# A change to a kernel

A Trainium2 kernel in raw Bass for eight cores. Each change is traced through the code before it is run; then its result is given, and at the end why.

## The inputs

From the reference program:

~~~python
kernel_name = 'mk_recurrent_d1_jaxref_4096_94b1a7'
def setup_inputs(seed: int = 0):
    np.random.seed(seed)
    _w = jnp.asarray
    def _L0_attn_setup():
        import jax, jax.numpy as jnp
        import numpy as np
        N_HEADS = 32
        N_KV_HEADS = 16
        N_EMBD = 4096
        HEAD_DIM = N_EMBD // N_HEADS
        GROUPS = N_HEADS // N_KV_HEADS
        KV_DIM = N_KV_HEADS * HEAD_DIM
        SCALE = 1.0 / np.sqrt(np.float32(N_HEADS))
        key = jax.random.key(seed)
        ks = jax.random.split(key, 4)
        B, T, C = (1, 2048, N_EMBD)
        s = 1.0 / np.sqrt(np.float32(C))
        return {'x': jax.random.normal(ks[0], (B, T, C), dtype=jnp.float32), 'Wq': jax.random.normal(ks[1], (C, C), dtype=jnp.float32) * s, 'bq': jnp.zeros((C,), dtype=jnp.float32), 'Wk': jax.random.normal(ks[2], (KV_DIM, C), dtype=jnp.float32) * s, 'bk': jnp.zeros((KV_DIM,), dtype=jnp.float32), 'Wv': jax.random.normal(ks[3], (KV_DIM, C), dtype=jnp.float32) * s, 'bv': jnp.zeros((KV_DIM,), dtype=jnp.float32)}
    _L0_attn_in = _L0_attn_setup()
    def _L0_ffn_setup():
        import jax, jax.numpy as jnp
        import numpy as np
        R = 16
        ALPHA = 32
        SCALING = ALPHA / R
        E = 8
        TOP_K = 2
        key = jax.random.key(seed)
        ks = jax.random.split(key, 5)
        B, S, D = (4, 2048, 4096)
        x = jax.random.normal(ks[0], (B, S, D), dtype=jnp.float32)
        base_W = jax.random.normal(ks[1], (D, D), dtype=jnp.float32) * 0.02
        router_W = jax.random.normal(ks[2], (E, D), dtype=jnp.float32) * 0.02
        lora_A = jax.random.normal(ks[3], (E, D, R), dtype=jnp.float32) * 0.02
        lora_B = jax.random.normal(ks[4], (E, R, D), dtype=jnp.float32) * 0.02
        return {'x': x, 'base_W': base_W, 'router_W': router_W, 'lora_A': lora_A, 'lora_B': lora_B}
    _L0_ffn_in = _L0_ffn_setup()
    _d = {
        "L0_attn_x": _L0_attn_in["x"],
        "L0_attn_Wq": _L0_attn_in["Wq"],
        "L0_attn_bq": _L0_attn_in["bq"],
        "L0_attn_Wk": _L0_attn_in["Wk"],
        "L0_attn_bk": _L0_attn_in["bk"],
        "L0_attn_Wv": _L0_attn_in["Wv"],
        "L0_attn_bv": _L0_attn_in["bv"],
        "L0_ffn_base_W": _L0_ffn_in["base_W"],
        "L0_ffn_router_W": _L0_ffn_in["router_W"],
        "L0_ffn_lora_A": _L0_ffn_in["lora_A"],
        "L0_ffn_lora_B": _L0_ffn_in["lora_B"],
    }
    _x0 = _d["L0_attn_x"]
    _d["L0_attn_x"] = jax.random.normal(jax.random.fold_in(jax.random.key(seed), 1), (4, 2048, 4096), dtype=_x0.dtype)
    del _x0
    return _d
~~~

## The kernel

This version passes the check below.

~~~python
import numpy as np
import ml_dtypes
import concourse.bass as bass
import concourse.mybir as mybir
from concourse.bass_utils import run_bass_kernel_spmd
from contextlib import ExitStack
F32 = mybir.dt.float32
BF16 = mybir.dt.bfloat16
AF = mybir.ActivationFunctionType
ALU = mybir.AluOpType
AX = mybir.AxisListType
T = 2048
C = 4096
NCH = 32
NH = 8
SCALE = 1.0 / float(np.sqrt(np.float32(32)))
EPS = 1e-5
NEG = -1e30
G = 5
NHALF = NH * 48
NPT = 24
NPTT = 24
NT = 8
LAG = 8.0
LAST_LAG = 4.0
NF = NH * 16
NSTEP = NH * 32
THREE = NHALF - 18
def step_of(s):
    r = s % 32
    pair = r // 4
    return s // 32, pair if r % 2 else 15 - pair, (r // 2) % 2
def halves_of(s):
    i, qb, _ = step_of(s)
    r = s % 32
    first = 48 * i + r + (r + 1) // 2
    nk = 128 * (qb + 1)
    return [(first + h, k, min(nk, k + 1024)) for h, k in enumerate(range(0, nk, 1024))]
def step_of_half(n):
    r = n % 48
    return 32 * (n // 48) + (2 * (r // 3) + (1 if r % 3 == 2 else 0))
def slot_of(n):
    return n % 2 if n < THREE else (n - THREE + 2) % 3
def slot_before(n):
    return n - 2 if n < THREE else n - 3 if n > THREE else -1
def max_no(s):
    return sum(3 if len(halves_of(r)) == 2 else 1 for r in range(s + 1))
def ring_places(blocks):
    place, older, pos, owner = [], [], 0, [None] * blocks
    for n in range(NHALF):
        _, k0, k1 = next(h for h in halves_of(step_of_half(n)) if h[0] == n)
        w = (k1 - k0) // 128
        if pos + w > blocks:
            pos = 0
        place.append(pos)
        older.append(sorted({o for o in owner[pos:pos + w] if o is not None}))
        owner[pos:pos + w] = [n] * w
        pos += w
    return place, older
def base_row(f):
    return f // 16, (15 - f % 16 // 2) if f % 2 == 0 else f % 16 // 2
def base_no(i, m):
    return 16 * i + (2 * (15 - m) if m >= 8 else 2 * m + 1)
def ts_order(i):
    return (0, 1, 2, 3) if i == 0 else (3, 0, 2, 1)
def kvq_no(tile):
    kind, i, ts = tile[0:3]
    at = ts_order(i).index(ts)
    if i == 0:
        return 4 * at + {"K": 0, "V": 1, "Q": 2}[kind] + (tile[3] if kind == "Q" else 0)
    if kind == "Q":
        return 16 * i + 8 + 4 * (at // 2) + 2 * tile[3] + at % 2
    return 16 * i + {"K": at, "V": 4 + at}[kind]
def v_no(i, ts):
    return 4 * i + ts_order(i).index(ts)
def build_order():
    kvq = []
    for p in range(1, NH):
        tiles = [("K", p, ts) for ts in ts_order(p)] + [("V", p, ts) for ts in ts_order(p)]
        tiles += [("Q", p, ts, j) for pair in ((3, 0), (2, 1)) for j in range(2) for ts in pair]
        kvq += [(t, k) for t in tiles for k in range(4)]
    base_at = {}
    for f in range(NF):
        p = f % 16 // 2
        last = f >= NF - 16
        lead = 1 if last else (3 * p) // 7 + f % 2
        for k in range(2):
            at = max(0, 32 * (f // 16) + 4 * p + 2 * (f % 2) - lead + k * last)
            base_at.setdefault(at, []).append((("F",) + base_row(f), k))
    pt_older, ptt_older = ring_places(NPT)[1], ring_places(NPTT)[1]
    items, soon, late, put = [], [], [], set()
    clock, vector_free, scalar_free, exp_end = 0.0, 0.0, 0.0, {}
    def put_item(it):
        nonlocal clock
        if it[0] == "X" and it[2] == 0 and it[1] >= 4:
            put_needed(("O", it[1] - 4))
        items.append(it)
        put.add(it)
        if it[0] == "O":
            clock = max(clock, exp_end[halves_of(it[1])[-1][0]] + 3.0) + 0.06 * (step_of(it[1])[1] + 1)
        elif it[0] == "S":
            clock = max(clock, exp_end.get(slot_before(halves_of(it[1])[it[2]][0]), 0.0) + 0.2)
            clock += (halves_of(it[1])[it[2]][2] - halves_of(it[1])[it[2]][1]) / 2400.0
    def put_ready():
        soon.sort()
        while soon and soon[0][0] <= clock:
            put_item(soon.pop(0)[1])
    def put_needed(it):
        soon.sort()
        while it not in put:
            put_item(soon.pop([e[1][0] for e in soon].index(it[0]))[1])
    def put_piece(tile, k):
        nonlocal clock
        put_ready()
        if tile[0] == "F" and k == 0 and base_no(*tile[1:]) >= G:
            f = base_no(*tile[1:]) - G
            put_needed(("O", 32 * (f // 16) + 4 * (f % 16 // 2) + 2 + f % 2))
        put_item(("P", tile, k))
        clock += 1.75
        late[:] = [(c - 1, it) for c, it in late]
        while late and late[0][0] <= 0:
            put_item(late.pop(0)[1])
        if tile[0] == "V" and k == 3:
            late.append((1, ("VT", tile[1], tile[2])))
    def free_for(n):
        old = slot_before(n)
        steps = [step_of_half(q) for m in (pt_older[old] if old >= 0 else []) for q in ptt_older[m] + [m - NT]]
        for t in range(max(steps + [-1]) + 1):
            put_needed(("O", t))
        if old >= 0:
            t = step_of_half(old)
            put_needed(("X", t, old - halves_of(t)[0][0]))
    n = 8
    for tile, k in kvq[:n]:
        put_piece(tile, k)
    for i in range(NH):
        stop = min(64 * i + 46, len(kvq))
        weight = [1.0 + 0.2 * (step_of(s)[1] >= 8) for s in range(32 * i, 32 * i + 32)]
        if i == NH - 1:
            weight = [2.0] * 16 + [1.0] * 16
        base = sum(len(base_at.get(s, [])) for s in range(32 * i, 32 * i + 32))
        total, placed = stop - n + base, 0
        for s in range(32 * i, 32 * i + 32):
            pieces = list(base_at.get(s, []))
            target = round(total * sum(weight[:s % 32 + 1]) / sum(weight))
            i2, qb2, j2 = step_of(min(s + 2, NSTEP - 1))
            due = kvq.index((("Q", i2, qb2 // 4, j2), 3)) if i2 > 0 else 0
            while n < stop and (placed + len(pieces) < target or s % 32 == 31 or n <= due):
                pieces.append(kvq[n])
                n += 1
            placed += len(pieces)
            put_ready()
            for e in [e[1] for e in soon if e[1][0] == "S"]:
                put_needed(e)
            halves = halves_of(s)
            first = halves[0][0]
            free_for(first)
            put_item(("S", s, 0))
            at = clock
            if len(halves) == 2:
                free_for(first + 1)
                at = max(clock, exp_end.get(slot_before(first + 1), 0.0) + 0.3)
                soon.append((at, ("S", s, 1)))
                at += 0.1 + (halves[1][2] - halves[1][1]) / 2400.0
            keys = 128 * (step_of(s)[1] + 1)
            vector_free = max(vector_free + keys / 960.0 + 0.8, at + (halves[-1][2] - halves[-1][1]) / 960.0 + 0.8)
            scalar_free = max(scalar_free, vector_free)
            for h, (m, k0, k1) in enumerate(halves):
                soon.append((scalar_free - 0.2, ("X", s, h)))
                scalar_free += 0.3 + (k1 - k0) / 960.0
                exp_end[m] = scalar_free
            soon.append((scalar_free + (LAG if i < NH - 1 else LAST_LAG), ("O", s)))
            for tile, k in pieces:
                put_piece(tile, k)
    clock += 1000.0
    put_ready()
    return items
def count_order(items):
    ends, bank, prev, pieces = {}, {}, {}, 0
    last, holder = [-3, -2, 10 ** 6], [None, None, None]
    def begin(tile):
        b = last.index(min(last))
        if tile[0] == "F" and base_no(*tile[1:]) >= NF - 8:
            b = 2
        elif tile[0:3] == ("Q", NH - 1, 1):
            b = last.index(min(last[:2]))
        bank[tile], prev[tile] = b, holder[b]
        last[b], holder[b] = 10 ** 6, tile
    def end(tile):
        ends[tile] = pieces - 1
        last[bank[tile]] = ends[tile]
    for ts in range(4):
        for tile in [("K", 0, ts), ("V", 0, ts), ("Q", 0, ts, 0), ("Q", 0, ts, 1)]:
            begin(tile)
            pieces += 4
            end(tile)
    last[2] = -1
    for it in items:
        if it[0] == "P":
            if it[2] == 0:
                begin(it[1])
            pieces += 1
            if it[2] == (1 if it[1][0] == "F" else 3):
                end(it[1])
    return ends, bank, prev, holder[:2]
def build_program():
    nc = bass.Bass("TRN2", target_bir_lowering=False)
    xb = nc.dram_tensor("xb", [4, 128, NCH, 512], F32, kind="ExternalInput")
    wkqv = nc.dram_tensor("wkqv", [33, 128, 4096], F32, kind="ExternalInput")
    wf = nc.dram_tensor("wf", [NH, 128, 8192], F32, kind="ExternalInput")
    lBi = nc.dram_tensor("lBi", [NH, 128, 256], F32, kind="ExternalInput")
    rti = nc.dram_tensor("rti", [128, 256], F32, kind="ExternalInput")
    bqi = nc.dram_tensor("bqi", [128, 16], F32, kind="ExternalInput")
    bki = nc.dram_tensor("bki", [128, 8], F32, kind="ExternalInput")
    bvi = nc.dram_tensor("bvi", [128, 8], F32, kind="ExternalInput")
    idbi = nc.dram_tensor("idbi", [128, 128], BF16, kind="ExternalInput")
    idfi = nc.dram_tensor("idfi", [8, 8], F32, kind="ExternalInput")
    maski = nc.dram_tensor("maski", [128, 128], BF16, kind="ExternalInput")
    xsel = nc.dram_tensor("xsel", [NH, T, 256], F32, kind="ExternalInput")
    out = nc.dram_tensor("out", [NH, T, 256], F32, kind="ExternalOutput")
    ORDER = build_order()
    ENDS, BANK, PREV, LEFT = count_order(ORDER)
    with ExitStack() as stack:
        en = stack.enter_context
        xn = en(nc.sbuf_tensor("xn", [128, 4, NCH, 512], BF16))
        wr = [en(nc.sbuf_tensor("wr%d" % r, [128, 4096], BF16)) for r in range(2)]
        wfs = en(nc.sbuf_tensor("wfs", [128, 8192], BF16))
        kT = [en(nc.sbuf_tensor("kT%d" % r, [128, T], BF16)) for r in range(2)]
        vt = [en(nc.sbuf_tensor("vt%d" % r, [128, T], BF16)) for r in range(2)]
        qT = [en(nc.sbuf_tensor("qT%d" % j, [128, T], BF16)) for j in range(2)]
        pp = en(nc.sbuf_tensor("pp", [128, 128 * (NPT + NPTT)], BF16))
        midgT = en(nc.sbuf_tensor("midgT", [128, T], BF16))
        gt = en(nc.sbuf_tensor("gt", [128, G * 256], F32))
        vT = en(nc.sbuf_tensor("vT", [128, 512], BF16))
        lB = en(nc.sbuf_tensor("lB", [128, 256], BF16))
        idb = en(nc.sbuf_tensor("idb", [128, 128], BF16))
        ones = en(nc.sbuf_tensor("ones", [128, 32], BF16))
        idf = en(nc.sbuf_tensor("idf", [8, 8], F32))
        maskn = en(nc.sbuf_tensor("maskn", [128, 128], BF16))
        bq = en(nc.sbuf_tensor("bq", [128, 16], F32))
        bk = en(nc.sbuf_tensor("bk", [128, 8], F32))
        bv = en(nc.sbuf_tensor("bv", [128, 8], F32))
        konst = en(nc.sbuf_tensor("konst", [128, 1], F32))
        negm = en(nc.sbuf_tensor("negm", [128, 12], F32))
        rsum = en(nc.sbuf_tensor("rsum", [128, 12], F32))
        rcp = en(nc.sbuf_tensor("rcp", [128, 4], F32))
        PT, PT_OLD = ring_places(NPT)
        PTT, PTT_OLD = ring_places(NPTT)
        gslot = [gt[:, 256 * n:256 * (n + 1)] for n in range(G)]
        sqb = [pp[:, 0:2048].rearrange("p (c t) -> p c t", t=512),
               pp[:, 2048:4096].rearrange("p (c t) -> p c t", t=512)]
        p32 = [gt[:, 0:512], gt[:, 512:1024]]
        mean, rt = gt[:, 1024:1152], gt.bitcast(BF16)[:, 2304:2560]
        lA = [kT[1], vt[1]]
        m32, v32, r32 = midgT.bitcast(F32)[:, 512:1024], gt[:, 0:512], gt[:, 512:1024]
        rb, mb = midgT[:, 0:512], midgT[:, 512:1024]
        lgT = pp.bitcast(F32)[0:8, 0:2048]
        lgn, l0 = gt[:, 0:128], gt[:, 128:256]
        kp, ex = gt[:, 256:384], gt[:, 384:512]
        m1, m2 = gt[:, 512:528], gt[:, 528:544]
        te, iv = gt[:, 544:560], gt[:, 560:576]
        wrep, wbig = pp[:, 0:T], pp[:, T:2 * T]
        S = en(nc.psum_tensor("S", [128, 2048], F32))
        Ob = en(nc.psum_tensor("Ob", [128, 512], F32))
        pjs = en(nc.psum_tensor("pj", [128, 1536], F32))
        pj = [pjs[:, 512 * b:512 * b + 512] for b in range(3)]
        Tb = pj[2]
        Tb16 = pjs.bitcast(BF16)[:, 2048:3072]
        sums, sqs = S[:, 1024:1536], S[:, 1536:2048]
        sem = {}
        for n in (["const_in", "cast_in", "konst_set", "sq_done", "sq_used", "p32_v", "p32_s", "mean_mm",
                   "ln_row", "ln_act", "xn_op", "lg_mm", "lg_ev", "gate_v", "gate_s", "mid_mm", "mid_done",
                   "pj_mm", "kvq_free", "s_mm", "masked", "max_done", "exp_done", "t_mm", "t_ev", "o_mm",
                   "sum_done", "rcp_done", "o_ev", "th_done", "g_done", "lb_in", "v_in"] + ["t_in%d" % n for n in range(NT)]
                  + ["xin%d" % n for n in range(16)]
                  + ["wr%d_in%d" % (r, k) for r in range(2) for k in range(4)]
                  + ["wf_in0", "wf_in1", "la_in0", "la_in1"]
                  + ["preset%d" % n for n in range(8)]
                  + ["out_st%d" % n for n in range(G)]):
            sem[n] = en(nc.semaphore(n))
        def ring_no(tile):
            kind, i = tile[0], tile[1]
            if i == 0:
                return {"K": 0, "V": 1}[kind]
            return {"K": 4 * i - 2, "V": 4 * i - 1, "Q": 4 * i + (tile[3] if kind == "Q" else 0)}[kind]
        def ring_chunks(k):
            return [8 * m + 2 * k + c for m in range(4) for c in range(2)]
        def av_ready(n):
            return sem["t_in%d" % (n % NT)], 16 * (n // NT + 1)
        def probs(n, k0, k1):
            return pp[:, 128 * PT[n]:128 * PT[n] + k1 - k0]
        def probs_t(n, k0, k1):
            return pp[:, 128 * (NPT + PTT[n]):128 * (NPT + PTT[n]) + k1 - k0]
        def scores(n):
            return pjs[:, 0:1024] if slot_of(n) == 2 else S[:, 1024 * slot_of(n):1024 * slot_of(n) + 1024]
        def block(ts):
            return slice(512 * ts, 512 * ts + 512)
        def tensor_program(E):
            def wait_bank(old):
                if old is not None and old[0] == "F":
                    E.wait_ge(sem["g_done"], base_no(old[1], old[2]) + 2)
                elif old is not None:
                    E.wait_ge(sem["kvq_free"], kvq_no(old) + 1)
            def proj_piece(tile, k):
                ts, dst = tile[2], pj[BANK[tile]]
                if tile[0] == "Q" and tile[1] == 0:
                    w, n = wfs[:, 4096 * tile[3]:4096 * (tile[3] + 1)], 0
                    insem = sem["wf_in%d" % tile[3]]
                else:
                    n = ring_no(tile) // 2
                    w, insem = wr[ring_no(tile) % 2], sem["wr%d_in%d" % (ring_no(tile) % 2, k)]
                E.wait_ge(insem, 16 * (n + 1))
                if k == 0:
                    wait_bank(PREV[tile])
                chunks = ring_chunks(k) if tile[1] > 0 else range(8 * k, 8 * k + 8)
                for no, ch in enumerate(chunks):
                    if tile == ("K", 0, ts) and ch % 4 == 0:
                        E.wait_ge(sem["xn_op"], 16 * ts + 2 * (ch // 4) + 2)
                    m = nc.tensor.matmul(dst[:, :], w[:, 128 * ch:128 * ch + 128], xn[:, ts, ch, :],
                                         start=(k == 0 and no == 0), stop=(k == 3 and no == 7))
                m.then_inc(sem["pj_mm"], 1)
            def base_piece(tile, k):
                _, i, tb = tile
                dst = pj[BANK[tile]][:, 0:256]
                E.wait_ge(sem["wf_in%d" % k], 16 + 64 * (i + 1))
                if k == 0:
                    wait_bank(PREV[tile])
                for ch in range(16 * k, 16 * k + 16):
                    m = nc.tensor.matmul(dst, xn[:, tb // 4, ch, 128 * (tb % 4):128 * (tb % 4) + 128], wfs[:, 256 * ch:256 * ch + 256],
                                     start=(ch == 0), stop=False)
                if k == 1:
                    E.wait_ge(sem["lb_in"], 16 * (i + 1))
                    if i == 0 and tb == 15:
                        E.wait_ge(sem["mid_done"], 4)
                    m = nc.tensor.matmul(dst, midgT[:, 128 * tb:128 * tb + 128], lB[:, :], start=False, stop=True)
                m.then_inc(sem["pj_mm"], 1)
            def statistics(ts, e):
                n = 8 * ts + e
                if ts > 0 and e == 0:
                    E.wait_ge(sem["ln_row"], 6 * (ts - 1) + 3)
                E.wait_ge(sem["xin%d" % (4 * ts + e // 2)], 16)
                for c in range(4):
                    nc.tensor.matmul(sums[32 * c:32 * c + 32, :], ones[:, :], xn[:, ts, 4 * e + c, :],
                                     start=(e == 0), stop=(e == 7))
                E.wait_ge(sem["sq_done"], n + 1)
                for c in range(4):
                    m = nc.tensor.matmul(sqs[32 * c:32 * c + 32, :], ones[:, :], sqb[n % 2][:, c, :],
                                         start=(e == 0), stop=(e == 7))
                m.then_inc(sem["sq_used"], 1)
            def means(ts):
                E.wait_ge(sem["p32_v"], ts + 1)
                E.wait_ge(sem["p32_s"], ts + 1)
                nc.tensor.matmul(sums, mean, p32[0], start=True, stop=True)
                nc.tensor.matmul(sqs, mean, p32[1], start=True, stop=True).then_inc(sem["mean_mm"], 1)
            def low_rank(ts):
                if ts == 2:
                    E.wait_ge(sem["ln_row"], 6 * 3 + 3)
                for ch in range(NCH):
                    if ts == 0 and ch % 16 == 0:
                        E.wait_ge(sem["la_in%d" % (ch // 16)], 16)
                    w = lA[ch // 16][:, 128 * (ch % 16):128 * (ch % 16) + 128]
                    m = nc.tensor.matmul(S[:, block(ts)], w, xn[:, ts, ch, :], start=(ch == 0), stop=(ch == NCH - 1))
                m.then_inc(sem["mid_mm"], 1)
            E.wait_ge(sem["konst_set"], 3)
            for e in range(8):
                statistics(0, e)
            means(0)
            for ts in range(4):
                for n, tile in enumerate([("K", 0, ts), ("V", 0, ts)]):
                    for k in range(4):
                        proj_piece(tile, k)
                        if ts < 3:
                            statistics(ts + 1, 4 * n + k)
                    if tile == ("K", 0, 3):
                        E.wait_ge(sem["cast_in"], 16)
                        for ch in range(NCH):
                            for t4 in range(4):
                                m = nc.tensor.matmul(Ob[32 * t4:32 * t4 + 8, :], rt[:, 8 * ch:8 * ch + 8], xn[:, t4, ch, :],
                                                     start=(ch == 0), stop=(ch == NCH - 1))
                        m.then_inc(sem["lg_mm"], 1)
                if ts == 3:
                    E.wait_ge(sem["lg_ev"], 4)
                    E.wait_ge(sem["const_in"], 16 * 6)
                    for tc in range(16):
                        m = nc.tensor.transpose(Tb[:, 8 * tc:8 * tc + 8], lgT[:, 128 * tc:128 * tc + 128], idf[:, :])
                    m.then_inc(sem["t_mm"], 1)
                for k in range(4):
                    proj_piece(("Q", 0, ts, 0), k)
                    if k == 0 and ts < 3:
                        means(ts + 1)
                for k in range(4):
                    proj_piece(("Q", 0, ts, 1), k)
                if ts == 3:
                    for r in range(2):
                        E.wait_ge(sem["gate_v"], 10)
                        E.wait_ge(sem["t_ev"], r + 1)
                        for b in range(8):
                            tc = 8 * r + b
                            m = nc.tensor.transpose(Tb16[:, 128 * b:128 * b + 128], wrep[:, 128 * tc:128 * tc + 128], idb[:, :])
                        m.then_inc(sem["t_mm"], 1)
                low_rank(ts)
            E.wait_ge(sem["t_ev"], 3)
            for it in ORDER:
                if it[0] == "P":
                    if it[1][0] == "F":
                        base_piece(it[1], it[2])
                    else:
                        proj_piece(it[1], it[2])
                elif it[0] == "S":
                    s, h = it[1], it[2]
                    i, qb, j = step_of(s)
                    n, k0, k1 = halves_of(s)[h]
                    if h == 0:
                        E.wait_ge(sem["kvq_free"], max(kvq_no(("K", i, t)) for t in range(qb // 4 + 1)) + 1)
                        E.wait_ge(sem["kvq_free"], kvq_no(("Q", i, qb // 4, j)) + 1)
                    if n < 2:
                        E.wait_ge(sem["mid_done"], 4)
                    elif n == THREE:
                        for tile in LEFT:
                            wait_bank(tile)
                    else:
                        E.wait_ge(sem["exp_done"], slot_before(n) + 1)
                    slot = scores(n)
                    for k in range(k0, k1, 512):
                        e = min(k1, k + 512)
                        m = nc.tensor.matmul(slot[:, k - k0:e - k0], qT[j][:, 128 * qb:128 * qb + 128],
                                             kT[i % 2][:, k:e], start=True, stop=True)
                    m.then_inc(sem["s_mm"], 1)
                elif it[0] == "O":
                    s = it[1]
                    i, qb, j = step_of(s)
                    E.wait_ge(sem["v_in"], 16 * max(v_no(i, t) + 1 for t in range(qb // 4 + 1)))
                    if s > 0:
                        E.wait_ge(sem["o_ev"], s)
                    for n, k0, k1 in halves_of(s):
                        E.wait_ge(*av_ready(n))
                        for k in range(k0, k1, 128):
                            m = nc.tensor.matmul(Ob[:, 0:128],
                                                 probs_t(n, k0, k1)[:, k - k0:k - k0 + 128], vt[i % 2][:, k:k + 128],
                                                 start=(k == 0), stop=(k == 128 * qb))
                    m.then_inc(sem["o_mm"], 1)
        def vector_program(E):
            nc.vector.memset(konst[:, :], EPS).then_inc(sem["konst_set"], 1)
            nc.vector.memset(ones[:, :], 1.0).then_inc(sem["konst_set"], 1)
            nc.vector.memset(mean, 1.0 / (32 * C)).then_inc(sem["konst_set"], 1)
            for ts in range(4):
                r0 = 6 * ts
                E.wait_ge(sem["sq_used"], 8 * ts + 8)
                nc.vector.tensor_copy(p32[0], sums).then_inc(sem["p32_v"], 1)
                E.wait_ge(sem["mean_mm"], ts + 1)
                nc.vector.tensor_copy(m32, sums).then_inc(sem["ln_row"], 1)
                E.wait_ge(sem["ln_row"], r0 + 1)
                nc.vector.tensor_mul(v32, m32, m32).then_inc(sem["ln_row"], 1)
                E.wait_ge(sem["ln_row"], r0 + 2)
                nc.vector.tensor_sub(v32, sqs, v32).then_inc(sem["ln_row"], 1)
                E.wait_ge(sem["ln_row"], r0 + 3)
                nc.vector.tensor_scalar(v32, v32, 0.0, None, ALU.max).then_inc(sem["ln_row"], 1)
                E.wait_ge(sem["ln_act"], 2 * ts + 2)
                nc.vector.tensor_copy(rb, r32).then_inc(sem["ln_row"], 1)
                nc.vector.scalar_tensor_tensor(mb, m32, -1.0, r32, ALU.mult, ALU.mult).then_inc(sem["ln_row"], 1)
                E.wait_ge(sem["ln_row"], r0 + 6)
                for q in range(8):
                    xq = xn[:, ts, 4 * q:4 * q + 4, :]
                    n = 16 * ts + 2 * q
                    nc.vector.tensor_mul(xq, xq, rb.unsqueeze(1).to_broadcast([128, 4, 512])).then_inc(sem["xn_op"], 1)
                    E.wait_ge(sem["xn_op"], n + 1)
                    nc.vector.tensor_add(xq, xq, mb.unsqueeze(1).to_broadcast([128, 4, 512])).then_inc(sem["xn_op"], 1)
                    if ts == 0 and q == 0:
                        E.wait_ge(sem["const_in"], 16 * 6)
                        nc.vector.tensor_scalar(bq[:, :], bq[:, :], SCALE, None, ALU.mult).then_inc(sem["konst_set"], 1)
                        nc.vector.tensor_scalar(bv[:, :], bv[:, :], 0.5, None, ALU.mult).then_inc(sem["konst_set"], 1)
            E.wait_ge(sem["lg_mm"], 1)
            for t4 in range(4):
                nc.vector.tensor_copy(lgT[:, block(t4)], Ob[32 * t4:32 * t4 + 8, :]).then_inc(sem["lg_ev"], 1)
            E.wait_ge(sem["t_mm"], 1)
            nc.vector.tensor_copy(lgn, Tb[:, 0:128]).then_inc(sem["t_ev"], 1)
            E.wait_ge(sem["t_ev"], 1)
            e8 = "p (c e) -> p c e"
            lgn3, l03, kp3, ex3 = (a.rearrange(e8, e=8) for a in (lgn, l0, kp, ex))
            nc.vector.tensor_reduce(m1, lgn3, AX.X, ALU.max).then_inc(sem["gate_v"], 1)
            E.wait_ge(sem["gate_v"], 1)
            nc.vector.tensor_sub(l03, lgn3, m1.unsqueeze(2).to_broadcast([128, 16, 8])).then_inc(sem["gate_v"], 1)
            E.wait_ge(sem["gate_v"], 2)
            nc.vector.tensor_scalar(kp, l0, 0.0, None, ALU.is_ge).then_inc(sem["gate_v"], 1)
            E.wait_ge(sem["gate_v"], 3)
            nc.vector.scalar_tensor_tensor(kp, kp, NEG, l0, ALU.mult, ALU.add).then_inc(sem["gate_v"], 1)
            E.wait_ge(sem["gate_v"], 4)
            nc.vector.tensor_reduce(m2, kp3, AX.X, ALU.max).then_inc(sem["gate_v"], 1)
            E.wait_ge(sem["gate_v"], 5)
            nc.vector.tensor_tensor(kp3, l03, m2.unsqueeze(2).to_broadcast([128, 16, 8]), ALU.is_ge).then_inc(sem["gate_v"], 1)
            E.wait_ge(sem["gate_s"], 2)
            nc.vector.tensor_scalar(iv, te, 0.5, 0.5, ALU.mult, ALU.add).then_inc(sem["gate_v"], 1)
            E.wait_ge(sem["gate_v"], 7)
            nc.vector.reciprocal(iv, iv).then_inc(sem["gate_v"], 1)
            nc.vector.tensor_mul(ex, ex, kp).then_inc(sem["gate_v"], 1)
            E.wait_ge(sem["gate_v"], 9)
            nc.vector.tensor_mul(kp3, ex3, iv.unsqueeze(2).to_broadcast([128, 16, 8])).then_inc(sem["g_done"], 1)
            E.wait_ge(sem["g_done"], 1)
            nc.vector.tensor_copy(wrep.rearrange("p (c r) -> p c r", r=16),
                                  kp.unsqueeze(2).to_broadcast([128, 128, 16])).then_inc(sem["gate_v"], 1)
            for r in range(2):
                E.wait_ge(sem["t_mm"], r + 2)
                nc.vector.tensor_copy(wbig[:, 1024 * r:1024 * r + 1024], Tb16[:, :]).then_inc(sem["t_ev"], 1)
            E.wait_ge(sem["t_ev"], 3)
            for ts in range(4):
                E.wait_ge(sem["mid_mm"], ts + 1)
                nc.vector.tensor_mul(midgT[:, block(ts)], S[:, block(ts)], wbig[:, block(ts)]).then_inc(sem["mid_done"], 1)
            for it in ORDER:
                if it[0] == "S":
                    s, h = it[1], it[2]
                    n, k0, k1 = halves_of(s)[h]
                    both = len(halves_of(s)) == 2
                    row = scores(n)[:, 0:k1 - k0]
                    c = 3 * (s % 4)
                    E.wait_ge(sem["s_mm"], n + 1)
                    if s >= 4 and h == 0:
                        E.wait_ge(sem["exp_done"], halves_of(s - 4)[-1][0] + 1)
                    if h == both:
                        diag = scores(n)[:, k1 - k0 - 128:k1 - k0]
                        nc.vector.tensor_add(diag, diag, maskn[:, :]).then_inc(sem["masked"], 1)
                        E.wait_ge(sem["masked"], s + 1)
                    nc.vector.tensor_reduce(negm[:, c + h:c + h + 1], row, AX.X, ALU.max,
                                            negate=True).then_inc(sem["max_done"], 1)
                    if both and h == 1:
                        E.wait_ge(sem["max_done"], max_no(s) - 1)
                        nc.vector.tensor_tensor(negm[:, c + 2:c + 3], negm[:, c:c + 1], negm[:, c + 1:c + 2],
                                                ALU.min).then_inc(sem["max_done"], 1)
                elif it[0] == "P" and it[1][0] == "F" and it[2] == 1:
                    _, i, m = it[1]
                    f = base_no(i, m)
                    E.wait_ge(sem["th_done"], f + 1)
                    nc.vector.scalar_tensor_tensor(gslot[f % G], gslot[f % G], 1.0, pj[BANK[it[1]]][:, 0:256],
                                                   ALU.add, ALU.mult).then_inc(sem["g_done"], 1)
                elif it[0] == "O":
                    s = it[1]
                    i, qb, j = step_of(s)
                    f = base_no(i, qb)
                    c = 3 * (s % 4)
                    E.wait_ge(sem["exp_done"], halves_of(s)[-1][0] + 1)
                    if len(halves_of(s)) == 2:
                        nc.vector.tensor_add(rsum[:, c + 2:c + 3], rsum[:, c:c + 1],
                                             rsum[:, c + 1:c + 2]).then_inc(sem["sum_done"], 1)
                        E.wait_ge(sem["sum_done"], 16 * i + s % 32 // 2 + 1)
                        c += 2
                    nc.vector.reciprocal(rcp[:, s % 4:s % 4 + 1], rsum[:, c:c + 1]).then_inc(sem["rcp_done"], 1)
                    E.wait_ge(sem["rcp_done"], s + 1)
                    E.wait_ge(sem["o_mm"], s + 1)
                    E.wait_ge(sem["g_done"], f + 2)
                    gj = gslot[f % G][:, 128 * j:128 * j + 128]
                    nc.vector.scalar_tensor_tensor(gj, Ob[:, 0:128], rcp[:, s % 4:s % 4 + 1], gj,
                                                   ALU.mult, ALU.mult).then_inc(sem["o_ev"], 1)
        def scalar_program(E):
            def evict(tile):
                kind, i, ts = tile[0:3]
                src = pj[BANK[tile]]
                E.wait_ge(sem["pj_mm"], ENDS[tile] + 1)
                if kind == "K":
                    if i >= 2:
                        E.wait_ge(sem["s_mm"], 48 * (i - 1))
                    nc.scalar.activation(kT[i % 2][:, block(ts)], src[:, :], AF.Identity,
                                         bias=bk[:, i:i + 1]).then_inc(sem["kvq_free"], 1)
                elif kind == "V":
                    if v_no(i, ts) > 0:
                        E.wait_ge(sem["v_in"], 16 * v_no(i, ts))
                    nc.scalar.activation(vT[:, :], src[:, :], AF.Identity, bias=bv[:, i:i + 1],
                                         scale=0.5).then_inc(sem["kvq_free"], 1)
                else:
                    j = tile[3]
                    if i >= 1:
                        readers = [r for r in range(32 * (i - 1), 32 * i) if step_of(r)[1] // 4 == ts and step_of(r)[2] == j]
                        E.wait_ge(sem["s_mm"], halves_of(readers[-1])[-1][0] + 1)
                    n = 8 * j + i
                    nc.scalar.activation(qT[j][:, block(ts)], src[:, :], AF.Identity, bias=bq[:, n:n + 1],
                                         scale=SCALE).then_inc(sem["kvq_free"], 1)
            nc.scalar.preload_act_table_set("natural_log_exp_and_others")
            def squares(ts, e):
                n = 8 * ts + e
                E.wait_ge(sem["xin%d" % (n // 2)], 16)
                if n >= 2:
                    E.wait_ge(sem["sq_used"], n - 1)
                nc.scalar.activation(sqb[n % 2], xn[:, ts, 4 * e:4 * e + 4, :], AF.Square).then_inc(sem["sq_done"], 1)
            def partials(ts):
                E.wait_ge(sem["sq_used"], 8 * ts + 8)
                nc.scalar.activation(p32[1], sqs, AF.Identity).then_inc(sem["p32_s"], 1)
            def inverse_root(ts):
                E.wait_ge(sem["ln_row"], 6 * ts + 4)
                nc.scalar.activation(v32, v32, AF.Ln, bias=konst[:, 0:1]).then_inc(sem["ln_act"], 1)
                E.wait_ge(sem["ln_act"], 2 * ts + 1)
                nc.scalar.activation(r32, v32, AF.Exp, scale=-0.5).then_inc(sem["ln_act"], 1)
            for e in range(8):
                squares(0, e)
            E.wait_ge(sem["konst_set"], 3)
            partials(0)
            inverse_root(0)
            for ts in range(4):
                if ts < 3:
                    for e in range(5):
                        squares(ts + 1, e)
                else:
                    nc.scalar.preload_act_table_set("exp_and_others")
                if ts == 0:
                    E.wait_ge(sem["konst_set"], 5)
                evict(("K", 0, ts))
                if ts < 3:
                    for e in range(5, 8):
                        squares(ts + 1, e)
                    partials(ts + 1)
                evict(("V", 0, ts))
                if ts < 3:
                    inverse_root(ts + 1)
                else:
                    E.wait_ge(sem["gate_v"], 5)
                    nc.scalar.activation(ex, l0, AF.Exp).then_inc(sem["gate_s"], 1)
                    nc.scalar.activation(te, m2, AF.Exp).then_inc(sem["gate_s"], 1)
                evict(("Q", 0, ts, 0))
                evict(("Q", 0, ts, 1))
            def preset(f):
                i, m = base_row(f)
                rows = slice(128 * m, 128 * m + 128)
                E.dma_start(out[i, rows, :], xsel[i, rows, :]).then_inc(sem["preset%d" % (f % 8)], 16)
            preset(0)
            preset(1)
            for it in ORDER:
                if it[0] == "X":
                    s, h = it[1], it[2]
                    n, k0, k1 = halves_of(s)[h]
                    c = 3 * (s % 4)
                    E.wait_ge(sem["max_done"], max_no(s))
                    for o in PT_OLD[n]:
                        E.wait_ge(*av_ready(o))
                    if s >= 4 and h == 0:
                        E.wait_ge(sem["o_ev"], s - 3)
                    top = c + 2 if len(halves_of(s)) == 2 else c
                    nc.scalar.activation(probs(n, k0, k1), scores(n)[:, 0:k1 - k0], AF.Exp,
                                         bias=negm[:, top:top + 1], scale=1.0,
                                         accum_out=rsum[:, c + h:c + h + 1]).then_inc(sem["exp_done"], 1)
                elif it[0] == "P" and it[1][0] == "F":
                    if it[2] == 1:
                        _, i, m = it[1]
                        f = base_no(i, m)
                        E.wait_ge(sem["pj_mm"], ENDS[it[1]] + 1)
                        if f >= G:
                            E.wait_ge(sem["out_st%d" % (f % G)], 16 * (f // G))
                        nc.scalar.activation(gslot[f % G], pj[BANK[it[1]]][:, 0:256], AF.Tanh,
                                             scale=0.5).then_inc(sem["th_done"], 1)
                        if f + 2 < NF:
                            preset(f + 2)
                elif it[0] == "P" and it[2] == 3:
                    evict(it[1])
        def gpsimd_program(E):
            def load_ring(n, group, k):
                pairs = "p (m k c) -> p k m c"
                E.dma_start(wr[n % 2].rearrange(pairs, m=4, k=4)[:, k],
                            wkqv[group].rearrange(pairs, m=4, k=4)[:, k]).then_inc(sem["wr%d_in%d" % (n % 2, k)], 16)
            def load_first(n, group, k):
                E.dma_start(wr[n][:, 1024 * k:1024 * k + 1024],
                            wkqv[group, :, 1024 * k:1024 * k + 1024]).then_inc(sem["wr%d_in%d" % (n, k)], 16)
            def load_base(i, k):
                if k == 0:
                    E.dma_start(lB[:, :], lBi[i, :, :]).then_inc(sem["lb_in"], 16)
                each4 = "p (h m k c) -> p h k m c"
                E.dma_start(wfs.rearrange(each4, h=2, m=4, k=4)[:, k // 4, k % 4],
                            wf[i].rearrange(each4, h=2, m=4, k=4)[:, k // 4, k % 4]).then_inc(sem["wf_in%d" % (k // 4)], 16)
            def load_x(ts):
                for q in range(4):
                    E.dma_start(xn[:, ts, 8 * q:8 * q + 8, :],
                                xb[ts, :, 8 * q:8 * q + 8, :]).then_inc(sem["xin%d" % (4 * ts + q)], 16)
            load_x(0)
            for n, group in ((0, 0), (1, 8)):
                for k in range(4):
                    load_first(n, group, k)
            load_x(1)
            for j in range(2):
                E.dma_start(wfs[:, 4096 * j:4096 * j + 4096],
                            wkqv[16 + 8 * j, :, :]).then_inc(sem["wf_in%d" % j], 16)
            for h in range(2):
                E.dma_start(lA[h][:, :], wkqv[32, :, 2048 * h:2048 * h + 2048]).then_inc(sem["la_in%d" % h], 16)
            E.dma_start(rt, rti[:, :]).then_inc(sem["cast_in"], 16)
            load_x(2)
            load_x(3)
            E.wait_ge(sem["pj_mm"], ENDS[("K", 0, 3)] + 1)
            for k in range(4):
                load_ring(2, 1, k)
            E.wait_ge(sem["pj_mm"], ENDS[("V", 0, 3)] + 1)
            for k in range(4):
                load_ring(3, 9, k)
            E.wait_ge(sem["pj_mm"], ENDS[("Q", 0, 3, 1)] + 1)
            for k in range(8):
                load_base(0, k)
            ring_next, base_next, done = [], [], 64
            for it in ORDER:
                if it[0] == "P":
                    tile, k = it[1], it[2]
                    i = tile[1]
                    while tile[0] == "F" and base_next and base_next[0][1] < 4 * k + 4:
                        load_base(*base_next.pop(0))
                    while tile[0] != "F" and ring_next and ring_next[0][0] == ring_no(tile) and ring_next[0][2] <= k:
                        load_ring(*ring_next.pop(0))
                    done += 1
                    nxt = {("K", i, 1): (4 * i, 16 + i), ("V", i, 1): (4 * i + 1, 24 + i),
                           ("Q", i, 1, 0): (4 * i + 2, i + 1), ("Q", i, 1, 1): (4 * i + 3, 9 + i)}.get(tile)
                    if k == 3 and nxt is not None and nxt[0] <= 4 * (NH - 1) + 1:
                        E.wait_ge(sem["pj_mm"], done)
                        ring_next += [(nxt[0], nxt[1], q) for q in range(4)]
                    if tile[0] == "F" and base_no(i, tile[2]) % 16 == 15 and k == 1 and i < NH - 1:
                        E.wait_ge(sem["pj_mm"], done)
                        base_next += [(i + 1, q) for q in range(8)]
                    if base_next:
                        E.wait_ge(sem["pj_mm"], done)
                        load_base(*base_next.pop(0))
                    if ring_next:
                        E.wait_ge(sem["pj_mm"], done)
                        load_ring(*ring_next.pop(0))
                elif it[0] == "O" and step_of(it[1])[2] == 1:
                    s = it[1]
                    i, qb, _ = step_of(s)
                    f = base_no(i, qb)
                    E.wait_ge(sem["preset%d" % (f % 8)], 16 * (f // 8 + 1))
                    E.wait_ge(sem["o_ev"], s + 1)
                    E.dma_start(out[i, 128 * qb:128 * qb + 128, :], gslot[f % G],
                                accum_op=ALU.add).then_inc(sem["out_st%d" % (f % G)], 16)
            for n in range(G):
                E.wait_ge(sem["out_st%d" % n], 16 * len(range(n, NF, G)))
        def sync_program(E):
            for dst, src in [(idb, idbi), (maskn, maski), (idf, idfi), (bq, bqi), (bk, bki), (bv, bvi)]:
                E.dma_start(dst[:, :], src[:, :]).then_inc(sem["const_in"], 16)
            def transpose_v(i, ts):
                E.wait_ge(sem["kvq_free"], kvq_no(("V", i, ts)) + 1)
                if i >= 2:
                    E.wait_ge(sem["o_mm"], 32 * (i - 1))
                E.dma_start_transpose(vt[i % 2][:, block(ts)].rearrange("p (b d) -> p b d", d=128),
                                      vT[:, :]).then_inc(sem["v_in"], 16)
            for ts in range(4):
                transpose_v(0, ts)
            for it in ORDER:
                if it[0] == "VT":
                    transpose_v(it[1], it[2])
                elif it[0] == "X":
                    n, k0, k1 = halves_of(it[1])[it[2]]
                    E.wait_ge(sem["exp_done"], n + 1)
                    gone = [step_of_half(o) for o in PTT_OLD[n] + ([n - NT] if n >= NT else [])]
                    if gone:
                        E.wait_ge(sem["o_mm"], max(gone) + 1)
                    E.dma_start_transpose(probs_t(n, k0, k1).rearrange("p (b q) -> p b q", q=128),
                                          probs(n, k0, k1)).then_inc(av_ready(n)[0], 16)
        with nc.Block() as block_:
            @block_.tensor
            def _(E):
                tensor_program(E)
            @block_.vector
            def _(E):
                vector_program(E)
            @block_.scalar
            def _(E):
                scalar_program(E)
            @block_.gpsimd
            def _(E):
                gpsimd_program(E)
            @block_.sync
            def _(E):
                sync_program(E)
    return nc
def _head_cols(h):
    return [np.concatenate([np.arange(q * 128, (q + 1) * 128) for q in (8 * h + i, 16 + 8 * h + i)])
            for i in range(NH)]
def _group(w):
    n = w.shape[0]
    return w.T.reshape(NCH, 128, n).transpose(1, 0, 2).reshape(128, NCH * n)
def _host_prep(inputs):
    x = np.asarray(inputs["L0_attn_x"])
    Wq = np.asarray(inputs["L0_attn_Wq"]); bq = np.asarray(inputs["L0_attn_bq"])
    Wk = np.asarray(inputs["L0_attn_Wk"]); bk = np.asarray(inputs["L0_attn_bk"])
    Wv = np.asarray(inputs["L0_attn_Wv"]); bv = np.asarray(inputs["L0_attn_bv"])
    bW = np.asarray(inputs["L0_ffn_base_W"])
    rW = np.asarray(inputs["L0_ffn_router_W"])
    lA = np.asarray(inputs["L0_ffn_lora_A"])
    lB = np.asarray(inputs["L0_ffn_lora_B"])
    idb = np.eye(128, dtype=ml_dtypes.bfloat16)
    idf = np.eye(8, dtype=np.float32)
    mask = np.where(np.arange(128)[None, :] > np.arange(128)[:, None], np.float32(NEG),
                    np.float32(0)).astype(ml_dtypes.bfloat16)
    rt = np.ascontiguousarray(_group(rW)).astype(np.float32)
    lAg = _group(lA.transpose(0, 2, 1).reshape(128, C))
    lBf = lB.reshape(128, C)
    halves = []
    for h in range(2):
        cols = _head_cols(h)
        kv = [np.arange(1024 * h + 128 * i, 1024 * h + 128 * i + 128) for i in range(NH)]
        qr = [c[128 * j:128 * j + 128] for j in range(2) for c in cols]
        groups = [Wk[r] for r in kv] + [Wv[r] for r in kv] + [Wq[r] for r in qr]
        halves.append(dict(
            wkqv=np.stack([_group(g) for g in groups] + [lAg]).astype(np.float32),
            wf=np.stack([_group(bW[c]) for c in cols]).astype(np.float32),
            lBi=np.stack([lBf[:, c] for c in cols]).astype(np.float32),
            bqi=np.ascontiguousarray(np.stack([bq[r] for r in qr], 1)).astype(np.float32),
            bki=np.ascontiguousarray(np.stack([bk[r] for r in kv], 1)).astype(np.float32),
            bvi=np.ascontiguousarray(np.stack([bv[r] for r in kv], 1)).astype(np.float32)))
    in_maps = []
    for c in range(8):
        b, h = c // 2, c % 2
        if h == 0:
            xb = np.ascontiguousarray(
                x[b].reshape(4, 512, NCH, 128).transpose(0, 3, 2, 1)).astype(np.float32)
        in_maps.append(dict(
            xb=xb, xsel=np.stack([x[b][:, cc] for cc in _head_cols(h)]).astype(np.float32),
            rti=rt, idbi=idb, idfi=idf, maski=mask, **halves[h]))
    return in_maps
def kernel(**inputs):
    in_maps = _host_prep(inputs)
    nc = build_program()
    res = run_bass_kernel_spmd(nc, in_maps, core_ids=list(range(8)))
    outp = np.zeros((4, T, C), dtype=np.float32)
    for c in range(8):
        b = c // 2
        o = np.asarray(res.results[c]["out"], dtype=np.float32)
        for i, cols in enumerate(_head_cols(c % 2)):
            outp[b][:, cols] = o[i]
    return outp
~~~

## The check

Each version is built for the chip and then run in the instruction-level simulator with its race detector on. The run must end, and the outputs must be finite and agree with the reference within bounds. A version can fail by a data race, a semaphore race, a deadlock, NaN or inf, wrong values, a read of memory that it has not written, or a refusal by the build. The simulator fills memory that was never written with NaN and refuses most reads of bytes that still belong to an earlier tile.

## Change 1, to the kernel above

~~~diff
--- before.py
+++ after.py
@@ -23,6 +23,7 @@
 NT = 8
 LAG = 8.0
 LAST_LAG = 4.0
+AHEAD = 6
 NF = NH * 16
 NSTEP = NH * 32
 THREE = NHALF - 18
@@ -83,7 +84,7 @@
     for f in range(NF):
         p = f % 16 // 2
         last = f >= NF - 16
-        lead = 1 if last else (3 * p) // 7 + f % 2
+        lead = (1 if last else (3 * p) // 7 + f % 2) - (p == 0)
         for k in range(2):
             at = max(0, 32 * (f // 16) + 4 * p + 2 * (f % 2) - lead + k * last)
             base_at.setdefault(at, []).append((("F",) + base_row(f), k))
@@ -203,6 +204,36 @@
             if it[2] == (1 if it[1][0] == "F" else 3):
                 end(it[1])
     return ends, bank, prev, holder[:2]
+def ring_no(tile):
+    kind, i = tile[0], tile[1]
+    if i == 0:
+        return {"K": 0, "V": 1}[kind]
+    return {"K": 4 * i - 2, "V": 4 * i - 1, "Q": 4 * i + (tile[3] if kind == "Q" else 0)}[kind]
+def load_plan(items):
+    pieces = [(it[1], it[2]) for it in items if it[0] == "P"]
+    first, last = {}, {}
+    for p, (tile, k) in enumerate(pieces):
+        if tile[0] == "F":
+            parts = [("F", tile[1], 4 * k + q) for q in range(4)]
+        else:
+            parts = [("R", ring_no(tile), k)]
+        for part in parts:
+            first.setdefault(part, p)
+            last[part] = p
+    free, plan, at = {}, {}, -9.0
+    for part in first:
+        old = (part[0], part[1] - (1 if part[0] == "F" else 2), part[2])
+        if old in last:
+            free.setdefault(last[old], []).append(part)
+    ready = []
+    for p in range(len(pieces)):
+        ready = sorted(ready + free.get(p, []), key=lambda part: (first[part], part[2]))
+        room = [(first[part] - AHEAD - p) / (n + 1.0) for n, part in enumerate(ready)]
+        while ready and (p - at >= min(room + [3.0]) or first[ready[0]] <= p + AHEAD):
+            plan.setdefault(p, []).append(ready.pop(0))
+            at = p
+            room = [(first[part] - AHEAD - p) / (n + 1.0) for n, part in enumerate(ready)]
+    return plan
 def build_program():
     nc = bass.Bass("TRN2", target_bir_lowering=False)
     xb = nc.dram_tensor("xb", [4, 128, NCH, 512], F32, kind="ExternalInput")
@@ -220,6 +251,7 @@
     out = nc.dram_tensor("out", [NH, T, 256], F32, kind="ExternalOutput")
     ORDER = build_order()
     ENDS, BANK, PREV, LEFT = count_order(ORDER)
+    PLAN = load_plan(ORDER)
     with ExitStack() as stack:
         en = stack.enter_context
         xn = en(nc.sbuf_tensor("xn", [128, 4, NCH, 512], BF16))
@@ -278,11 +310,6 @@
                   + ["preset%d" % n for n in range(8)]
                   + ["out_st%d" % n for n in range(G)]):
             sem[n] = en(nc.semaphore(n))
-        def ring_no(tile):
-            kind, i = tile[0], tile[1]
-            if i == 0:
-                return {"K": 0, "V": 1}[kind]
-            return {"K": 4 * i - 2, "V": 4 * i - 1, "Q": 4 * i + (tile[3] if kind == "Q" else 0)}[kind]
         def ring_chunks(k):
             return [8 * m + 2 * k + c for m in range(4) for c in range(2)]
         def av_ready(n):
@@ -656,7 +683,7 @@
                 E.dma_start(wr[n][:, 1024 * k:1024 * k + 1024],
                             wkqv[group, :, 1024 * k:1024 * k + 1024]).then_inc(sem["wr%d_in%d" % (n, k)], 16)
             def load_base(i, k):
-                if k == 0:
+                if k == 4:
                     E.dma_start(lB[:, :], lBi[i, :, :]).then_inc(sem["lb_in"], 16)
                 each4 = "p (h m k c) -> p h k m c"
                 E.dma_start(wfs.rearrange(each4, h=2, m=4, k=4)[:, k // 4, k % 4],
@@ -687,30 +714,17 @@
             E.wait_ge(sem["pj_mm"], ENDS[("Q", 0, 3, 1)] + 1)
             for k in range(8):
                 load_base(0, k)
-            ring_next, base_next, done = [], [], 64
+            done = 0
             for it in ORDER:
                 if it[0] == "P":
-                    tile, k = it[1], it[2]
-                    i = tile[1]
-                    while tile[0] == "F" and base_next and base_next[0][1] < 4 * k + 4:
-                        load_base(*base_next.pop(0))
-                    while tile[0] != "F" and ring_next and ring_next[0][0] == ring_no(tile) and ring_next[0][2] <= k:
-                        load_ring(*ring_next.pop(0))
                     done += 1
-                    nxt = {("K", i, 1): (4 * i, 16 + i), ("V", i, 1): (4 * i + 1, 24 + i),
-                           ("Q", i, 1, 0): (4 * i + 2, i + 1), ("Q", i, 1, 1): (4 * i + 3, 9 + i)}.get(tile)
-                    if k == 3 and nxt is not None and nxt[0] <= 4 * (NH - 1) + 1:
-                        E.wait_ge(sem["pj_mm"], done)
-                        ring_next += [(nxt[0], nxt[1], q) for q in range(4)]
-                    if tile[0] == "F" and base_no(i, tile[2]) % 16 == 15 and k == 1 and i < NH - 1:
-                        E.wait_ge(sem["pj_mm"], done)
-                        base_next += [(i + 1, q) for q in range(8)]
-                    if base_next:
-                        E.wait_ge(sem["pj_mm"], done)
-                        load_base(*base_next.pop(0))
-                    if ring_next:
-                        E.wait_ge(sem["pj_mm"], done)
-                        load_ring(*ring_next.pop(0))
+                    for kind, n, k in PLAN.get(done - 1, []):
+                        E.wait_ge(sem["pj_mm"], 64 + done)
+                        if kind == "F":
+                            load_base(n, k)
+                        else:
+                            i, r = (n + 2) // 4, (n + 2) % 4
+                            load_ring(n, (i, 8 + i, 16 + i, 24 + i)[r], k)
                 elif it[0] == "O" and step_of(it[1])[2] == 1:
                     s = it[1]
                     i, qb, _ = step_of(s)
~~~

### Trace

1. The diff, in order.
   - `AHEAD = 6`: a constant for the new planner.
   - `build_order`: `lead` drops by one for `p == 0`, so the F tiles of `f % 16` in {0, 1} move one step later, the last round included.
   - `ring_no` moves to module level and `load_plan` is new. It maps a piece index to the weight loads that follow that piece.
   - `PLAN = load_plan(ORDER)`; the inner `ring_no` goes.
   - `load_base`: `lB` is loaded with part 4 instead of part 0 (`lb_in`).
   - `gpsimd_program`: the `ring_next`/`base_next` queues become `PLAN`, with the wait `pj_mm >= 64 + done`. This touches `wr`, `wfs`, `lB`, `wr*_in*` and `wf_in*`.

2. Does the planner overwrite weights still being read? Ring part `("R", n, k)` becomes free at `last[("R", n-2, k)]`. The load waits `pj_mm >= 64 + done` with `done - 1 = p`, so the piece that last read the old part has completed. `load_ring` writes columns (m, k, c) of 256, the same ones as `ring_chunks(k)` = 8m+2k+c. Rings 2 and 3 have no predecessor in `last`, and the unchanged prologue loads them. The overwrite does not occur.

3. Group indices: n=4 gives i=1, r=2, group 17 = `16 + i`. n=5 gives 25. n=6 gives i=2, r=0, group 2. n=7 gives group 10. The old table had (4i, 16+i), (4i+1, 24+i), (4i+2, i+1), (4i+3, 9+i), so they agree.

4. `wfs`: parts 0..3 of round i+1 become free after the last k=0 piece of round i, parts 4..7 after the last k=1 piece. Each half issues four loads, so `wf_in` gains 64 a round, matching `16 + 64 * (i + 1)`. `lB` is read only by k=1 pieces and is replaced after the last of them. `lb_in >= 16*(i+1)` is still waited for inside k=1. The removed waits are replaced by the single `pj_mm` wait before every load. Any part within `AHEAD` pieces of its first use is forced out, so no load trails its reader in `ORDER`.

5. Now the moved F tiles. For vector, an "O" of step s waits `g_done >= f + 2`, and vector itself increments `g_done` when it meets the k=1 piece of tile f. So `("P", F, 1)` must stand before that "O" in `ORDER`. Nothing in `put_ready` or `put_item` enforces this; only the modelled times do. Does it still hold?

6. Last round, i=7. Step 225 has r=1, pair 0, so qb=0, j=0, and `base_no(7, 0)` = 113. Tile 113 has p=0 and f%2=1. Before the change, lead=1 gave at = 224+2-1+k = 225 and 226. Now lead = 1-1 = 0 gives 226 for k=0 and 227 for k=1. Tile 112 moves to 224 and 225.

7. Piece counts. `stop` was 64*6+46 = 430 and is now 448, so total = 18+32 = 50, with weights summing to 48. Targets for r=0,1,2 are round(2.08)=2, round(4.17)=4 and round(6.25)=6. Hence step 224: F112 k0 and one Q piece. Step 225: F112 k1 and one Q piece (due index 431 is that piece). Step 226: F113 k0 and one Q piece. Step 227 starts with F113 k1.

8. Clock by hand, with c0 = 0 after S(224,0), taking the vector and scalar models as caught up (about 1.9 and 1.6 a step against about 6 for the clock).
   - Second half: at = 0.53, `vector_free` = 0.53+1.07+0.8 = 2.39, exp_end[336] = 3.76, exp_end[337] = 5.13. O(224) is due at 5.13+4 = 9.13.
   - S(224,1) adds 0.43 and two pieces add 3.5, so the clock is 3.93.
   - S(225): max(3.93, 3.96)+0.05 = 4.01. `scalar_free` = max(5.13, 4.95)+0.43 = 5.56. O(225) is due at 5.56 + `LAST_LAG` 4.0 = 9.56.
   - Two pieces: 7.51. S(226,0): 7.94. S(226,1), put by the first `put_ready`: 8.36. F113 k0: 10.11.
   - Before the Q piece of step 226, `put_ready` runs at 10.11. O(224) at 9.13 goes out and the clock rises by 0.96. O(225) at 9.56 follows.
   So O(225) enters `ORDER` before F113 k1, which comes only in step 227.

9. Does that rest on the neglected terms? Pending "O" items such as O(223) only add to the clock (0.48), which moves F113 k1 still later. If scalar were behind instead, let E = exp_end[337]. S(225) then waits for exp_end[336]+0.2 = E-1.17. Two pieces bring E+2.4, the two halves of S(226) E+3.25, and F113 k0 E+5.0. O(225) is due near E+4.43, so the order is the same. With the old placement F113 k1 was the first piece of step 226, at about 8.4 to 8.9, ahead of O(224) and O(225); that agrees with the old version passing.

10. Could a forced put rescue it? `put_needed` in `put_piece` for tile 113 asks for O of f=108, step 192+24+2 = 218, already out. It only advances "O" items, never F pieces. No rescue there.

11. What the machine does: vector reaches O(225) and executes `E.wait_ge(sem["g_done"], f + 2)` = 115. The gating supplies one increment and tiles 0..112 supply 113, giving 114. The 115th is the `scalar_tensor_tensor` for F113, later in vector's own program. No other engine increments `g_done`, so vector stops for ever. Tensor then stalls on `o_ev` and on scores that wait for `exp_done`, and gpsimd on `o_ev`.

12. Other rounds: both pieces of f=16i+1 stand in step 32i+2 with `LAG` 8. With three pieces a step, F k1 comes near c0+14.6 or later, while O(32i) is due at c0+13.1 and then lifts the clock by 0.96, past O(32i+1) at about c0+15.1. That margin is thin or gone too, and a failure there would be the same self-wait. For f=16i, k1 is near the start of step 32i+1, well before O(32i), so that tile is safe.

13. Weighing: the load plan closes in every place tested, and its riskiest write, over `wr`, is closed by `E.wait_ge(sem["pj_mm"], 64 + done)`. The reordering puts an "O" ahead of the F piece it needs in vector's own stream. It is fixed by `ORDER` when the program is built, so it holds on every schedule. The forecast is a hang, in the last round at the latest.

Verdict before the run: it deadlocks (chance of passing: 7 in 100).

### Result

The version deadlocked.

~~~text
DeadlockException: Deadlock detected!
simulate(): machine quiescent with 5 timeline(s) still parked — deadlock:
  Core 0: DVE waits for an instruction of its own.
  Core 0: DVE is stuck at I-18389 (EventSemaphore, just before kernel.py:577): g_done (Sem130) is 114 and must be >= 115. DVE I-18397 (TensorScalarPtr, kernel.py:559) would add 1, but comes 8 instructions after this wait, on the same engine; 14 more instructions would add to it.
  Core 0: SP is stuck at I-23180 (EventSemaphore, just before kernel.py:758): exp_done (Sem122) is 341 and must be >= 342. ACT I-21069 (Activation, kernel.py:661) would add 1, but comes 3 instructions after I-21066, where ACT is stuck; 42 more instructions would add to it.
  Core 0: PL is stuck at I-22012 (EventSemaphore, just before kernel.py:734): o_ev (Sem128) is 225 and must be >= 227. DVE I-18390 (TensorScalarPtr, kernel.py:577) would add 1, but comes 1 instruction after I-18389, where DVE is stuck; 30 more instructions would add to it.
  Core 0: ACT is stuck at I-21066 (EventSemaphore, just before kernel.py:661): max_done (Sem121) is 455 and must be >= 456. DVE I-18395 (TensorReduce, kernel.py:549) would add 1, but comes 6 instructions after I-18389, where DVE is stuck; 56 more instructions would add to it.
  Core 0: PE is stuck at I-13633 (EventSemaphore, just before kernel.py:453): exp_done (Sem122) is 341 and must be >= 342. ACT I-21069 (Activation, kernel.py:661) would add 1, but comes 3 instructions after I-21066, where ACT is stuck; 42 more instructions would add to it.
~~~

## Trying a fix

Steps 6 to 11 found this fault: DVE, at `g_done` 114 of 115, waits in O(225) for its own F113 increment, and the other four engines follow. The `- (p == 0)` in `lead` is at fault for the last round, where `LAST_LAG` is 4.0; exempt that round.

~~~diff
--- before.py
+++ after.py
@@ -85,5 +85,5 @@
         p = f % 16 // 2
         last = f >= NF - 16
-        lead = (1 if last else (3 * p) // 7 + f % 2) - (p == 0)
+        lead = 1 if last else (3 * p) // 7 + f % 2 - (p == 0)
         for k in range(2):
             at = max(0, 32 * (f // 16) + 4 * p + 2 * (f % 2) - lead + k * last)
~~~

Tile 113 returns to steps 225 and 226, so its k=1 piece opens step 226 near 8.4 to 8.9, before O(225) at 9.56. The order up to step 194 is unchanged and was already passed by DVE. New risk: F112 k0 joins step 223, making round 6 total 97 instead of 96, which can shift later pieces and PLAN loads slightly. The tiles there have larger leads, so that weighs little; a race hidden behind the deadlock remains possible. Chance of passing: 86 in 100.

The patched version passed the check.

The run confirms that `- (p == 0)` in the last round was the fault; the patched version was not run on a chip. The patch cures it and gives up the one-step delay of tiles 112 and 113, while rounds 0 to 6 keep theirs and the load plan stays whole. Nothing in `put_item` enforces that the F piece precedes its O there, so that is the place to mend if lags or leads change again.

## Why change 1 failed

The rule comes from the code: a wait cannot be met by a later instruction of its own stream. Before the change, lead 1 in the last round kept the tile's second piece ahead of the O that needs it. The Trainium skill's page "TensorE: Matmul & The Clock Gate" gives VectorE a strict FIFO queue, so a chip would hang too (not run).

The trace in hindsight. Steps 5 to 8 and 11 decided it, and the recount of the step 8 times agrees.

Step 11 is false in "Tensor then stalls on `o_ev`": PE is parked on `exp_done`, 341 against 342, before a score half.

Step 12 is false in "then lifts the clock by 0.96, past O(32i+1)": with three pieces a step, tile 16i+1's first piece ends near c0+13.6, the lift brings c0+14.55, and O(32i+1) is due at c0+15.10, so its second piece goes first. The result settles that doubt: `g_done` reached 114, so rounds 0 to 6 got through, and the patched version keeps their leads.

The load plan of steps 2 to 4 is also in the patched version, which passed with it.

To carry over. When a generated issue order is retimed, check on each engine, in the first, middle and last round, that the instruction incrementing a semaphore still precedes that engine's own wait for it. Check separately any round that has its own lag constant, as `LAST_LAG` gives the last one here.
